# A change to a kernel

A Trainium2 kernel in Tile for eight cores. Each change is traced through the code before it is run; then its result is given, and at the end why.

## The reference

~~~python
import numpy as np
import jax
import jax.numpy as jnp
def _softmax(x, axis=-1):
    return jax.nn.softmax(x, axis=axis)
def _gelu(x):
    return jax.nn.gelu(x, approximate=True)
def _silu(x):
    return jax.nn.silu(x)
def _sigmoid(x):
    return jax.nn.sigmoid(x)
def _layernorm(x, axis=-1, eps=1e-05):
    m = jnp.mean(x, axis=axis, keepdims=True)
    v = jnp.var(x, axis=axis, keepdims=True)
    return (x - m) / jnp.sqrt(v + eps)
def _scatter_add(tgt, idx, src, axis=0):
    return tgt.at[idx].add(src)
def _segment_sum(src, seg, n):
    return jax.ops.segment_sum(src, seg, n)
kernel_name = 'mk_adj_resnorm_d2_adj_r2_0a8c50'
def setup_float32(seed: int=0):
    np.random.seed(seed)
    _w = jnp.asarray
    def _rec_inputs():
        import jax
        import jax.numpy as jnp
        _gk = jax.random.key(0)
        x = -0.0003482 + 1 * jax.random.normal(jax.random.fold_in(_gk, 1), (8, 1024, 512), jnp.float32)
        _a = jax.random.bernoulli(jax.random.fold_in(_gk, 2), 0.00390625, (8, 1024, 1024))
        _a = jnp.logical_or(_a, jnp.swapaxes(_a, -1, -2))
        _a = jnp.logical_or(_a, jnp.eye(1024, dtype=bool))
        _af = _a.astype(jnp.float32)
        _af = _af * jax.random.uniform(jax.random.fold_in(_gk, 3), (8, 1024, 1024), jnp.float32, 0.05, 0.999837)
        adj = _af
        return (x, adj)
    x, adj = _rec_inputs()
    def _L0_gnn_setup():
        import jax, jax.numpy as jnp
        import numpy as np
        B, K, D = (256, 36, 512)
        N_KERNELS = 4
        OUT_DIM = 512
        OUT_PER_KERNEL = OUT_DIM // N_KERNELS
        key = jax.random.key(0)
        k1, k2, k3, k4, k5 = jax.random.split(key, 5)
        neighbourhood_features = jax.random.normal(k1, (B, K, D), dtype=jnp.float32)
        region_relation_weights = jax.random.uniform(k2, (B, K, K), dtype=jnp.float32)
        mean_relation = jax.random.uniform(k3, (N_KERNELS,), dtype=jnp.float32)
        precision_relation = jax.random.uniform(k4, (N_KERNELS,), dtype=jnp.float32)
        bound = 1.0 / np.sqrt(D)
        W = jax.random.uniform(k5, (N_KERNELS, OUT_PER_KERNEL, D), dtype=jnp.float32, minval=-bound, maxval=bound)
        return {'neighbourhood_features': neighbourhood_features, 'region_relation_weights': region_relation_weights, 'mean_relation': mean_relation, 'precision_relation': precision_relation, 'W': W}
    _L0_gnn_all = _L0_gnn_setup()
    _L0_gnn_in = {k: v for k, v in _L0_gnn_all.items() if k in ('mean_relation', 'precision_relation', 'W')}
    del _L0_gnn_all
    def _L1_gnn_setup():
        import jax, jax.numpy as jnp
        import numpy as np
        B, N, H, E = (64, 256, 512, 4)
        BN_EPS = 1e-05
        key = jax.random.key(0)
        ks = jax.random.split(key, 6)
        x = jax.random.normal(ks[0], (B, N, H), dtype=jnp.float32)
        adj = jax.random.uniform(ks[1], (B, N, N), dtype=jnp.float32)
        stdv = 1.0 / np.sqrt(H)
        expert_w = jax.random.uniform(ks[2], (E, H, H), minval=-stdv, maxval=stdv, dtype=jnp.float32)
        r_std = 1.0 / np.sqrt(H)
        router_w = jax.random.uniform(ks[3], (H, E), minval=-r_std, maxval=r_std, dtype=jnp.float32)
        router_b = jax.random.uniform(ks[4], (E,), minval=-r_std, maxval=r_std, dtype=jnp.float32)
        bn_gamma = jnp.ones((E, H), dtype=jnp.float32)
        bn_beta = jnp.zeros((E, H), dtype=jnp.float32)
        return {'x': x, 'adj': adj, 'router_w': router_w, 'router_b': router_b, 'expert_w': expert_w, 'bn_gamma': bn_gamma, 'bn_beta': bn_beta}
    _L1_gnn_all = _L1_gnn_setup()
    _L1_gnn_in = {k: v for k, v in _L1_gnn_all.items() if k in ('router_w', 'router_b', 'expert_w', 'bn_gamma', 'bn_beta')}
    del _L1_gnn_all
    return {'x': x, 'adj': adj, 'L0_gnn_mean_relation': _L0_gnn_in['mean_relation'], 'L0_gnn_precision_relation': _L0_gnn_in['precision_relation'], 'L0_gnn_W': _L0_gnn_in['W'], 'L1_gnn_router_w': _L1_gnn_in['router_w'], 'L1_gnn_router_b': _L1_gnn_in['router_b'], 'L1_gnn_expert_w': _L1_gnn_in['expert_w'], 'L1_gnn_bn_gamma': _L1_gnn_in['bn_gamma'], 'L1_gnn_bn_beta': _L1_gnn_in['bn_beta']}
def reference_float32(x, adj, L0_gnn_mean_relation, L0_gnn_precision_relation, L0_gnn_W, L1_gnn_router_w, L1_gnn_router_b, L1_gnn_expert_w, L1_gnn_bn_gamma, L1_gnn_bn_beta):
    import jax
    import jax.numpy as jnp
    def _L0_gnn_ref(neighbourhood_features, region_relation_weights, mean_relation, precision_relation, W):
        import jax, jax.numpy as jnp
        import numpy as np
        B, K, D = (256, 36, 512)
        N_KERNELS = 4
        OUT_DIM = 512
        OUT_PER_KERNEL = OUT_DIM // N_KERNELS
        b, k, d = neighbourhood_features.shape
        diff = (region_relation_weights[..., None] - mean_relation) ** 2
        w = jnp.exp(-0.5 * diff / (1e-14 + precision_relation ** 2))
        w = w / jnp.sum(w, axis=-1, keepdims=True)
        ws = jnp.sum(w, axis=2)
        weighted = ws[..., None] * neighbourhood_features[:, :, None, :]
        out = jnp.einsum('bknd,nod->bkno', weighted, W)
        return out.reshape(b, k, -1)
    def _L1_gnn_ref(x, adj, router_w, router_b, expert_w, bn_gamma, bn_beta):
        import jax, jax.numpy as jnp
        import numpy as np
        B, N, H, E = (64, 256, 512, 4)
        BN_EPS = 1e-05
        scores = x.mean(axis=1) @ router_w + router_b
        top1 = jnp.argmax(scores, axis=-1)
        n_exp = expert_w.shape[0]
        W = expert_w[top1]
        support = jnp.einsum('bnh,bhk->bnk', x, W)
        out = jnp.einsum('bnm,bmk->bnk', adj, support)
        s = jax.ops.segment_sum(out.sum(axis=1), top1, num_segments=n_exp)
        ss = jax.ops.segment_sum((out * out).sum(axis=1), top1, num_segments=n_exp)
        cnt = jax.ops.segment_sum(jnp.ones_like(top1, dtype=out.dtype), top1, num_segments=n_exp) * out.shape[1]
        cnt = jnp.maximum(cnt, 1.0)[:, None]
        mean = s / cnt
        var = ss / cnt - mean * mean
        m = mean[top1][:, None, :]
        inv = jax.lax.rsqrt(var[top1][:, None, :] + BN_EPS)
        y = (out - m) * inv * bn_gamma[top1][:, None, :] + bn_beta[top1][:, None, :]
        return jax.nn.relu(y)
    x = _layernorm(x + _L0_gnn_ref(x, adj, L0_gnn_mean_relation, L0_gnn_precision_relation, L0_gnn_W), axis=-1)
    x = _layernorm(x + _L1_gnn_ref(x, adj, L1_gnn_router_w, L1_gnn_router_b, L1_gnn_expert_w, L1_gnn_bn_gamma, L1_gnn_bn_beta), axis=-1)
    return x
_drawn_inputs = setup_float32
def setup_float32(seed=0):
    import zlib
    import numpy as np
    out = dict(_drawn_inputs(seed))
    spreads = {'L1_gnn_bn_gamma': (1.0, 0.2), 'L1_gnn_bn_beta': (0.0, 0.1)}
    factors = {}
    for name, (base, spread) in spreads.items():
        noise = np.random.default_rng([zlib.crc32(name.encode()), seed]).standard_normal(out[name].shape)
        drawn = base * np.exp(spread * noise) if base else spread * noise
        out[name] = jnp.asarray(drawn.astype(out[name].dtype))
    for name, factor in factors.items():
        out[name] = (out[name] * factor).astype(out[name].dtype)
    return out
def setup_inputs():
    return {k: jnp.asarray(v).astype(jnp.bfloat16) for k, v in setup_float32(0).items()}
def reference(**inputs):
    out = reference_float32(**{k: v.astype(jnp.float32) for k, v in inputs.items()})
    return jax.tree.map(lambda v: v.astype(jnp.bfloat16), out)
~~~

## The kernel

This version passes the check below.

~~~python
from contextlib import ExitStack
import concourse.bass as bass
import concourse.tile as tile
from concourse import mybir
from concourse.masks import make_identity
from concourse.libnrt import PhysicalAddress
from concourse.replica_groups import (
    get_dma_mask_from_physical,
    logical_to_physical_core_id,
)
BF = mybir.dt.bfloat16
F32 = mybir.dt.float32
I32 = mybir.dt.int32
U16 = mybir.dt.uint16
A = mybir.ActivationFunctionType
OP = mybir.AluOpType
AX = mybir.AxisListType
ET = mybir.EngineType
CORES = ("core_a", "core_b", "hbm")
def input_shard_spec():
    return {"x": (CORES, None, None), "adj": (CORES, None, None)}
def rsqrt_newton(nc, pool, v, y, n, iters, tag):
    t = pool.tile([128, n], F32, name="nr_t" + tag)
    nc.vector.tensor_scalar(y.bitcast(I32), v.bitcast(I32), -0.5, float(0x5F3759DF), op0=OP.mult, op1=OP.add)
    for _ in range(iters):
        nc.vector.tensor_mul(t[:], y, y)
        nc.vector.scalar_tensor_tensor(t[:], t[:], -0.5, v, op0=OP.mult, op1=OP.mult)
        nc.vector.scalar_tensor_tensor(y, t[:], 1.5, y, op0=OP.add, op1=OP.mult)
def kernel(tc, ins, outs):
    nc = tc.nc
    x, adj, out = ins["x"], ins["adj"], outs[0]
    with (
        nc.allow_low_precision("bf16 pipeline"),
        tc.sbuf_pool(name="const", bufs=1) as cp,
        tc.sbuf_pool(name="big", bufs=1) as bp,
        tc.sbuf_pool(name="tiny", bufs=2) as tp,
        tc.psum_pool(name="pd", bufs=2) as pd,
        tc.psum_pool(name="pu", bufs=1) as pup,
        tc.psum_pool(name="ps", bufs=1) as psm,
        tc.psum_pool(name="pm", bufs=4) as pm,
        ExitStack() as ctx,
        ExitStack() as order,
    ):
        adjT = bp.tile([128, 8, 1024], BF, name="adjT")
        wT = cp.tile([128, 4, 512], BF, name="wT")
        xT = bp.tile([128, 4, 1024], BF, name="xT")
        xs = bp.tile([128, 8, 512], BF, name="xs")
        ew = bp.tile([128, 4, 4, 512], BF, name="ew")
        mp = cp.tile([128, 8], BF, name="mp")
        nc.scalar.dma_start(out=mp[:, 0:4], in_=ins["L0_gnn_mean_relation"][:].partition_broadcast(128))
        nc.scalar.dma_start(out=mp[:, 4:8], in_=ins["L0_gnn_precision_relation"][:].partition_broadcast(128))
        def load_adjT(c):
            nc.sync.dma_start_transpose(
                out=adjT[:, :, c * 128 : (c + 1) * 128], in_=adj[0, c * 128 : (c + 1) * 128, :]
            )
        load_adjT(0)
        load_adjT(1)
        nc.sync.dma_start_transpose(out=wT[:], in_=ins["L0_gnn_W"][:, :, :].rearrange("n o d -> (n o) d"))
        nc.sync.dma_start_transpose(out=xT[:, :, 0:512], in_=x[0, 0:512, :])
        nc.sync.dma_start(out=xs[:], in_=x[0, :, :].rearrange("(c p) d -> p c d", p=128))
        load_adjT(2)
        nc.sync.dma_start_transpose(out=xT[:, :, 512:1024], in_=x[0, 512:1024, :])
        for c in range(3, 8):
            load_adjT(c)
        rw = cp.tile([128, 4, 4], BF, name="rw")
        nc.sync.dma_start(out=rw[:], in_=ins["L1_gnn_router_w"][:, :].rearrange("(b p) e -> p b e", p=128))
        rb = cp.tile([128, 4], BF, name="rb")
        nc.sync.dma_start(out=rb[:], in_=ins["L1_gnn_router_b"][:].partition_broadcast(128))
        gbn = cp.tile([32, 128], BF, name="gbn")
        nc.sync.dma_start(out=gbn[0:16, :], in_=ins["L1_gnn_bn_gamma"][:, :].rearrange("e (b p) -> (e b) p", p=128))
        nc.sync.dma_start(out=gbn[16:32, :], in_=ins["L1_gnn_bn_beta"][:, :].rearrange("e (b p) -> (e b) p", p=128))
        for e in range(4):
            nc.sync.dma_start(
                out=ew[:, e], in_=ins["L1_gnn_expert_w"][e, :, :].rearrange("(b p) k -> p b k", p=128)
            )
        ident = cp.tile([128, 128], BF, name="ident")
        make_identity(nc, ident[:])
        identf = cp.tile([128, 128], F32, name="identf")
        make_identity(nc, identf[:])
        ones = cp.tile([128, 1], BF, name="ones")
        nc.gpsimd.memset(ones[:], 1.0)
        onesf = cp.tile([128, 128], F32, name="onesf")
        nc.gpsimd.memset(onesf[:], 1.0)
        eps = cp.tile([128, 1], F32, name="eps")
        nc.gpsimd.memset(eps[:], 1e-5)
        io4 = cp.tile([128, 4], F32, name="io4")
        for e in range(4):
            nc.gpsimd.memset(io4[:, e : e + 1], float(e - 4))
        sc = cp.tile([128, 4], F32, name="sc")
        p2 = cp.tile([128, 4], F32, name="p2")
        nc.vector.tensor_mul(p2[:], mp[:, 4:8], mp[:, 4:8])
        nc.vector.tensor_scalar(p2[:], p2[:], 1e-14, 2.0, op0=OP.add, op1=OP.mult)
        rsqrt_newton(nc, cp, p2[:], sc[:], 4, 3, "sc")
        bi = cp.tile([128, 4], F32, name="bi")
        nc.vector.scalar_tensor_tensor(bi[:], sc[:], -1.0, mp[:, 0:4], op0=OP.mult, op1=OP.mult)
        x1 = bp.tile([128, 8, 512], BF, name="x1")
        xw = bp.tile([128, 8, 4, 128], BF, name="xw")
        pcs = psm.tile([128, 8, 4], F32, name="pcs")
        delta = cp.tile([64, 8], F32, name="delta")
        rwf = cp.tile([128, 4, 5], F32, name="rwf")
        cs5 = cp.tile([128, 5], F32, name="cs5")
        gb = cp.tile([128, 2, 4, 4], F32, name="gb")
        PX = {}
        def make_xw(c):
            px = pm.tile([128, 4, 128], F32, name="pm")
            for d in range(4):
                nc.tensor.matmul(
                    px[:], lhsT=xT[:, d, c * 128 : (c + 1) * 128], rhs=wT[:, d, :], start=(d == 0), stop=(d == 3)
                )
            PX[c] = px
        def evac_xw(c):
            nc.scalar.activation(xw[:, c], PX[c][:], A.Copy)
        def late_constants():
            nc.vector.tensor_reduce(
                delta[:], identf[0:64, 0:64].rearrange("p (r c) -> p c r", c=8), axis=AX.X, op=OP.add
            )
            nc.vector.tensor_scalar(rwf[:, :, 0:4], rw[:].rearrange("p b e -> p e b"), 1.0 / 1024.0, None, op0=OP.mult)
            nc.vector.tensor_scalar(rwf[:, :, 4], rb[:], 1.0 / 128.0, None, op0=OP.mult)
            nc.vector.memset(cs5[:], 1.0)
        order.enter_context(tc.manual_schedule(engines={ET.Activation, ET.DVE, ET.PE, ET.Pool}))
        with tc.sbuf_pool(name="rot", bufs=2) as rp:
            E, S01, S23, Y0, T, MV, Y, NB, PU, DG = ({} for _ in range(10))
            def views(tile, cs, c):
                return tile[..., (c - cs[0]) * 128 : (c - cs[0] + 1) * 128]
            def derf(cs):
                w = 128 * len(cs)
                e = rp.tile([128, 4, 8, w], BF, name="e", bufs=3, padded_shape=[128, 4, 8, 256])
                src = adjT[:, :, cs[0] * 128 : cs[0] * 128 + w]
                for c in cs:
                    E[c] = views(e, cs, c)
                    for d, nm in ((S01, "s01"), (S23, "s23"), (Y0, "y0"), (T, "t")):
                        d[c] = rp.tile([128, 8, 128], BF, name=nm, bufs=3)
                halves = [(0, 4), (4, 8)] if cs == (7,) else [(0, 8)]
                for lo, hi in halves:
                    for n in range(4):
                        nc.scalar.activation(
                            e[:, n, lo:hi], src[:, lo:hi], A.Derivative_Erf, bias=bi[:, n : n + 1], scale=sc[:, n : n + 1]
                        )
                        if cs != (7,) and n == 1:
                            for c in cs:
                                nc.gpsimd.tensor_add(S01[c][:], E[c][:, 0], E[c][:, 1])
                if cs != (7,):
                    for c in cs:
                        nc.gpsimd.tensor_add(S23[c][:], E[c][:, 2], E[c][:, 3])
            def s_add(c, lo=0, hi=8):
                if c == 7:
                    nc.vector.tensor_add(S01[c][:, lo:hi], E[c][:, 0, lo:hi], E[c][:, 1, lo:hi])
                    nc.vector.tensor_add(S01[c][:, lo:hi], S01[c][:, lo:hi], E[c][:, 2, lo:hi])
                    nc.vector.tensor_add(S01[c][:, lo:hi], S01[c][:, lo:hi], E[c][:, 3, lo:hi])
                else:
                    nc.vector.tensor_add(S01[c][:], S01[c][:], S23[c][:])
            def n_y0(c, lo=0, hi=8):
                nc.vector.tensor_scalar(
                    Y0[c][:, lo:hi].bitcast(U16), S01[c][:, lo:hi].bitcast(U16), -1.0, 32499.0, op0=OP.mult, op1=OP.add
                )
            def n_t(c, lo, hi):
                nc.vector.tensor_mul(T[c][:, lo:hi], S01[c][:, lo:hi], Y0[c][:, lo:hi])
            def n_u(c, lo=0, hi=8):
                nc.vector.tensor_scalar(T[c][:, lo:hi], T[c][:, lo:hi], -1.0, 2.0005, op0=OP.mult, op1=OP.add)
            def n_r(c, lo, hi):
                nc.vector.tensor_mul(Y0[c][:, lo:hi], Y0[c][:, lo:hi], T[c][:, lo:hi])
            def diag(c, lo=0, hi=8):
                if lo == 0:
                    DG[c] = pd.tile([128, 4, 128], F32, name="pg")
                for b in range(lo, hi):
                    nc.tensor.matmul(
                        DG[c][:], lhsT=Y0[c][:, b, :], rhs=E[c][:, :, b, :], start=(b == 0), stop=(b == 7)
                    )
            def dmask(c):
                dg = rp.tile([128, 4, 128], BF, name="dg")
                nc.vector.tensor_mul(dg[:], DG[c][:], ident[:].unsqueeze(1).to_broadcast([128, 4, 128]))
                pu = pup.tile([128, 512], F32, name="pu")
                PU[c] = pu
                nc.tensor.matmul(pu[:], lhsT=ident[:], rhs=xs[:, c, :], start=True, stop=False, skip_group_check=True)
                for n in range(4):
                    nc.tensor.matmul(
                        pu[:, n * 128 : (n + 1) * 128], lhsT=dg[:, n], rhs=xw[:, c, n],
                        start=False, stop=(n == 3), skip_group_check=True,
                    )
            def stats(c):
                st = tp.tile([128, 6], F32, name="st")
                MV[c] = tp.tile([128, 2], F32, name="mv")
                nc.vector.bn_stats(st[:], PU[c][:])
                nc.vector.bn_aggr(MV[c][:], st[:])
            def rstd_ops(c):
                v = tp.tile([128, 1], F32, name="v")
                t = tp.tile([128, 1], F32, name="nt")
                y = Y[c] = tp.tile([128, 1], F32, name="y")
                nb = NB[c] = tp.tile([128, 1], F32, name="nb")
                mv = MV[c]
                ops = [
                    lambda: nc.vector.tensor_scalar(v[:], mv[:, 1:2], 1e-5, None, op0=OP.add),
                    lambda: nc.vector.tensor_scalar(
                        y[:].bitcast(I32), v[:].bitcast(I32), -0.5, float(0x5F3759DF), op0=OP.mult, op1=OP.add
                    ),
                ]
                for _ in range(2):
                    ops += [
                        lambda: nc.vector.scalar_tensor_tensor(t[:], y[:], y[:], v[:], op0=OP.mult, op1=OP.mult),
                        lambda: nc.vector.tensor_scalar(t[:], t[:], -0.5, 1.5, op0=OP.mult, op1=OP.add),
                        lambda: nc.vector.tensor_mul(y[:], y[:], t[:]),
                    ]
                ops.append(
                    lambda: nc.vector.scalar_tensor_tensor(nb[:], mv[:, 0:1], -1.0, y[:], op0=OP.mult, op1=OP.mult)
                )
                return ops
            def norm(c):
                nc.scalar.activation(x1[:, c, :], PU[c][:], A.Identity, bias=NB[c][:], scale=Y[c][:])
            def after_norm(c):
                for h in range(4):
                    nc.tensor.matmul(
                        pcs[:, c, h : h + 1], lhsT=x1[:, c, h * 128 : (h + 1) * 128], rhs=ones[:], start=True, stop=True
                    )
                for h in range(4):
                    nc.tensor.matmul(
                        pz0[h][:], lhsT=x1[:, c, h * 128 : (h + 1) * 128], rhs=adjT[:, c, 0:512],
                        start=(c == 0), stop=(c == 7),
                    )
            def step(c):
                ops = []
                def some(k):
                    for _ in range(min(k, len(ops))):
                        ops.pop(0)()
                s_add(c)
                if c >= 2:
                    stats(c - 2)
                n_y0(c)
                if c >= 2:
                    ops += rstd_ops(c - 2)
                some(1)
                n_t(c, 0, 4)
                some(1)
                n_t(c, 4, 8)
                some(1)
                n_u(c, 0, 4)
                some(1)
                n_u(c, 4, 8)
                some(1)
                n_r(c, 0, 4)
                some(1)
                n_r(c, 4, 8)
                some(1)
                if c >= 1:
                    dmask(c - 1)
                some(9)
                diag(c)
            for c in range(4):
                make_xw(c)
            derf((0,))
            derf((1,))
            for c in range(4):
                evac_xw(c)
            for c in range(4, 8):
                make_xw(c)
            step(0)
            derf((2,))
            for c in range(4, 8):
                evac_xw(c)
            pz0 = [pm.tile([128, 512], F32, name="pm") for _ in range(4)]
            step(1)
            derf((3,))
            step(2)
            norm(0)
            after_norm(0)
            derf((4,))
            step(3)
            norm(1)
            after_norm(1)
            derf((5,))
            step(4)
            norm(2)
            after_norm(2)
            derf((6,))
            late_constants()
            step(5)
            norm(3)
            after_norm(3)
            derf((7,))
            nc.scalar.preload_act_table_set("natural_log_exp_and_others")
            step(6)
            norm(4)
            after_norm(4)
            ops = []
            for lo in (0, 4):
                s_add(7, lo, lo + 4)
                if lo == 0:
                    stats(5)
                    ops = rstd_ops(5)
                else:
                    dmask(6)
                for f in (n_y0, n_t, n_u, n_r):
                    f(7, lo, lo + 4)
                    if ops:
                        ops.pop(0)()
                diag(7, lo, lo + 4)
                if lo == 0:
                    while ops:
                        ops.pop(0)()
                    norm(5)
                    after_norm(5)
            for c in (6, 7):
                if c == 7:
                    dmask(7)
                stats(c)
                y = Y[c] = tp.tile([128, 1], F32, name="y")
                nb = NB[c] = tp.tile([128, 1], F32, name="nb")
                nc.scalar.activation(y[:], MV[c][:, 1:2], A.Ln, bias=eps[:])
                nc.scalar.activation(y[:], y[:], A.Exp, scale=-0.5)
                nc.vector.scalar_tensor_tensor(nb[:], MV[c][:, 0:1], -1.0, y[:], op0=OP.mult, op1=OP.mult)
                norm(c)
                after_norm(c)
        lp = ctx.enter_context(tc.sbuf_pool(name="late", bufs=1))
        nc.vector.tensor_reduce(cs5[:, 0:4], pcs[:].rearrange("p c h -> p h c"), axis=AX.X, op=OP.add)
        prod = tp.tile([128, 4, 5], F32, name="prod")
        nc.vector.tensor_mul(prod[:], rwf[:], cs5[:].unsqueeze(1).to_broadcast([128, 4, 5]))
        part = tp.tile([128, 4], F32, name="part")
        nc.vector.tensor_reduce(part[:], prod[:], axis=AX.X, op=OP.add)
        psc = pd.tile([128, 4, 128], F32, name="pg")
        nc.tensor.matmul(psc[:, 0, 0:4], lhsT=onesf[:], rhs=part[:], start=True, stop=True)
        mx = tp.tile([128, 1], F32, name="mx")
        nc.vector.tensor_reduce(mx[:], psc[:, 0, 0:4], axis=AX.X, op=OP.max)
        cand = tp.tile([128, 4], F32, name="cand")
        nc.vector.scalar_tensor_tensor(cand[:], psc[:, 0, 0:4], mx[:], io4[:], op0=OP.is_equal, op1=OP.mult)
        t1 = tp.tile([128, 1], F32, name="t1")
        nc.vector.tensor_reduce(t1[:], cand[:], axis=AX.X, op=OP.min)
        t1i = tp.tile([128, 1], I32, name="t1i")
        nc.vector.tensor_scalar(t1i[:], t1[:], 4.0, None, op0=OP.add)
        oh = cp.tile([128, 4], F32, name="oh")
        nc.vector.tensor_scalar(oh[:], io4[:], t1[:], None, op0=OP.is_equal)
        zT = lp.tile([128, 4, 1024], BF, name="zT")
        oT = lp.tile([128, 4, 1024], BF, name="oT")
        bst = cp.tile([128, 4, 12], F32, name="bst")
        def evac(i, dst, src):
            if i % 2:
                nc.vector.tensor_copy(dst, src)
            else:
                nc.scalar.activation(dst, src, A.Copy)
        for nh in range(2):
            for h in range(4):
                if nh == 0:
                    pz = pz0[h]
                else:
                    pz = pm.tile([128, 512], F32, name="pm")
                    for m in range(8):
                        nc.tensor.matmul(
                            pz[:],
                            lhsT=x1[:, m, h * 128 : (h + 1) * 128],
                            rhs=adjT[:, m, 512:1024],
                            start=(m == 0),
                            stop=(m == 7),
                        )
                evac(h, zT[:, h, nh * 512 : (nh + 1) * 512], pz[:])
        pgb = pd.tile([128, 1024], BF, name="pg")
        nc.tensor.transpose(pgb[:, 0:32], gbn[:], ident[0:32, 0:32])
        nc.vector.tensor_copy(gb[:].rearrange("p g e b -> p (g e b)"), pgb[:, 0:32])
        reg = nc.tensor.value_load(t1i[0:1, 0:1], min_val=0, max_val=3)
        gbs = cp.tile([128, 2, 4], F32, name="gbs")
        gbt = tp.tile([128, 2, 4, 4], F32, name="gbt")
        nc.vector.tensor_mul(
            gbt[:],
            gb[:].rearrange("p g e b -> p g b e"),
            oh[:].unsqueeze(1).unsqueeze(1).to_broadcast([128, 2, 4, 4]),
        )
        nc.vector.tensor_reduce(gbs[:], gbt[:], axis=AX.X, op=OP.add)
        for nh in range(2):
            for k in range(4):
                po = pm.tile([128, 512], F32, name="pm")
                for h in range(4):
                    nc.tensor.matmul(
                        po[:],
                        lhsT=ew[:, bass.ds(reg, 1), h, k * 128 : (k + 1) * 128].rearrange("p e k -> p (e k)"),
                        rhs=zT[:, h, nh * 512 : (nh + 1) * 512],
                        start=(h == 0),
                        stop=(h == 3),
                    )
                nc.vector.bn_stats(bst[:, k, nh * 6 : nh * 6 + 6], po[:])
                nc.scalar.activation(oT[:, k, nh * 512 : (nh + 1) * 512], po[:], A.Copy)
        sts = cp.tile([128, 4, 2], F32, name="sts")
        for k in range(4):
            nc.vector.bn_aggr(sts[:, k, :], bst[:, k, :])
        msq = tp.tile([128, 4], F32, name="msq")
        nc.vector.tensor_mul(msq[:], sts[:, :, 0], sts[:, :, 0])
        nc.vector.tensor_add(sts[:, :, 1], sts[:, :, 1], msq[:])
        pst = pd.tile([128, 4, 128], F32, name="pg")
        nc.tensor.transpose(pst[0:8, 0, :], sts[:].rearrange("p k s -> p (k s)"), identf[:])
        pay = cp.tile([8, 132], F32, name="pay")
        nc.vector.tensor_copy(pay[:, 128:132], oh[0:8, :])
        nc.vector.tensor_copy(pay[:, 0:128], pst[0:8, 0, :])
        recv = lp.tile([64, 132], F32, name="recv")
        with tc.collective(replica_groups=[list(range(8))], shared_outs=[recv[:]], sems=1) as cc:
            inc = cc.remote_dma_broadcast_einops(recv[:], pay[:], remote_sem=cc.sems[0], repeat="R p c -> S (R p) c")
            cc.wait_inc(cc.sems[0], inc, acquire=[recv[:]])
        mt = tp.tile([64, 4], F32, name="mt")
        match = tp.tile([64, 1], F32, name="match")
        nc.vector.scalar_tensor_tensor(
            mt[:], recv[:, 128:132], 1.0, oh[0:64, :], op0=OP.mult, op1=OP.mult, accum_out=match[:]
        )
        sel = tp.tile([64, 9], F32, name="sel")
        nc.vector.tensor_scalar(sel[:, 0:8], delta[:], match[:], None, op0=OP.mult)
        pcnt = psm.tile([128, 8, 4], F32, name="pcs")[:, 0, 0:1]
        nc.tensor.matmul(pcnt, lhsT=onesf[0:64, :], rhs=match[:], start=True, stop=True)
        ptot = pd.tile([128, 4, 128], F32, name="pg")
        nc.tensor.matmul(ptot[:, 0, 0:8], lhsT=recv[:, 0:128], rhs=sel[:, 0:8], start=True, stop=True)
        rc = tp.tile([128, 1], F32, name="rc")
        nc.vector.tensor_scalar(rc[:], pcnt, 0.125, 1.0 / 1024.0, op0=OP.mult, op1=OP.max)
        nc.vector.reciprocal(rc[:], rc[:])
        tot = tp.tile([128, 4, 2], F32, name="tot")
        nc.vector.tensor_scalar(tot[:].rearrange("p k s -> p (k s)"), ptot[:, 0, 0:8], rc[:], None, op0=OP.mult)
        bv = tp.tile([128, 4], F32, name="bv")
        nc.vector.tensor_mul(bv[:], tot[:, :, 0], tot[:, :, 0])
        nc.vector.tensor_sub(bv[:], tot[:, :, 1], bv[:])
        bs = cp.tile([128, 4], F32, name="bs")
        nc.scalar.activation(bs[:], bv[:], A.Ln, bias=eps[:])
        nc.scalar.activation(bs[:], bs[:], A.Exp, scale=-0.5)
        nc.vector.tensor_mul(bs[:], bs[:], gbs[:, 0, :])
        bb = cp.tile([128, 4], F32, name="bb")
        nc.vector.tensor_mul(bb[:], tot[:, :, 0], bs[:])
        nc.vector.tensor_sub(bb[:], gbs[:, 1, :], bb[:])
        yT = lp.tile([128, 4, 1024], BF, name="yT")
        yo = lp.tile([128, 8, 512], BF, name="yo")
        gath = lp.tile([128, 8, 8, 512], BF, name="gath")
        for bl in [(0,), (1,), (2, 3), (4, 5), (6, 7)]:
            w = len(bl)
            lo, hi = bl[0] * 128, (bl[-1] + 1) * 128
            for k in range(4):
                if w == 1 and k % 2:
                    nc.vector.tensor_scalar(
                        yT[:, k, lo:hi], oT[:, k, lo:hi], bs[:, k : k + 1], bb[:, k : k + 1], op0=OP.mult, op1=OP.add
                    )
                    nc.vector.tensor_scalar(yT[:, k, lo:hi], yT[:, k, lo:hi], 0.0, None, op0=OP.max)
                else:
                    nc.scalar.activation(
                        yT[:, k, lo:hi], oT[:, k, lo:hi], A.Relu, bias=bb[:, k : k + 1], scale=bs[:, k : k + 1]
                    )
            fmv = tp.tile([128, w, 2], F32, name="fmv%d" % w)
            prs = []
            for i, b in enumerate(bl):
                pr = pm.tile([128, 512], F32, name="pm")
                nc.tensor.matmul(pr[:], lhsT=ident[:], rhs=x1[:, b, :], start=True, stop=False, skip_group_check=True)
                for k in range(4):
                    nc.tensor.matmul(
                        pr[:, k * 128 : (k + 1) * 128],
                        lhsT=yT[:, k, b * 128 : (b + 1) * 128],
                        rhs=ident[:],
                        start=False,
                        stop=(k == 3),
                        skip_group_check=True,
                    )
                fst = tp.tile([128, 6], F32, name="fst")
                nc.vector.bn_stats(fst[:], pr[:])
                nc.vector.bn_aggr(fmv[:, i, :], fst[:])
                prs.append(pr)
            fy = tp.tile([128, w], F32, name="fy%d" % w)
            nc.scalar.activation(fy[:], fmv[:, :, 1], A.Ln, bias=eps[:])
            nc.scalar.activation(fy[:], fy[:], A.Exp, scale=-0.5)
            fb = tp.tile([128, w], F32, name="fb%d" % w)
            nc.vector.scalar_tensor_tensor(fb[:], fmv[:, :, 0], -1.0, fy[:], op0=OP.mult, op1=OP.mult)
            for i, b in enumerate(bl):
                if i == 0:
                    nc.vector.tensor_scalar(
                        yo[:, b, :], prs[i][:], fy[:, i : i + 1], fb[:, i : i + 1], op0=OP.mult, op1=OP.add
                    )
                else:
                    nc.scalar.activation(
                        yo[:, b, :], prs[i][:], A.Identity, bias=fb[:, i : i + 1], scale=fy[:, i : i + 1]
                    )
        order.close()
        out_v = out[:, :, :].rearrange("r (b p) d -> p r b d", p=128)
        with tc.collective(replica_groups=[list(range(8))], shared_outs=[gath[:]], sems=8) as cc:
            for arm in tc.SwitchCoreId([ET.Pool, ET.SP], n=128):
                rank = arm.logical % 8
                phys = logical_to_physical_core_id(arm.logical - rank, arm.node_id_4)
                if rank == 0:
                    inc = 0
                    for r in range(1, 8):
                        p = logical_to_physical_core_id(arm.logical + r, arm.node_id_4)
                        inc += bin(get_dma_mask_from_physical(p, phys)).count("1")
                    cc.wait_entry_barrier(synchronizes=[gath[:, 0:1]])
                    for b in range(8):
                        cc.wait_inc(cc.sems[b], inc, acquire=[gath[:, 1:8, b, :]])
                    nc.sync.dma_start(out=out_v[:, 0, 0, :], in_=yo[:, 0, :])
                    for b in range(8):
                        if b < 7:
                            nc.sync.dma_start(out=out_v[:, 0, b + 1, :], in_=yo[:, b + 1, :])
                        nc.sync.dma_start(out=out_v[:, 1:8, b, :], in_=gath[:, 1:8, b, :])
                else:
                    pa = PhysicalAddress.from_phys(phys, node_id=arm.node_id_4)
                    mask = get_dma_mask_from_physical(arm.pa.phys, phys)
                    for b in range(8):
                        cc.remote_dma(
                            gath[:, rank, b, :],
                            yo[:, b, :],
                            remote_sem=cc.sems[b],
                            pid=pa.pnc,
                            routing_id=pa.rid,
                            dma_engine_mask=mask,
                        )
~~~

## The check

Each version is built for the chip and then run in the instruction-level simulator with its race detector on. The run must end, and the outputs must be finite and agree with the reference within bounds. A version can fail by a data race, a semaphore race, a deadlock, NaN or inf, wrong values, a read of memory that it has not written, or a refusal by the build. The simulator fills memory that was never written with NaN and refuses most reads of bytes that still belong to an earlier tile. Tile gives a tile its slot at its first write; tiles of one tag take their slots in the order in which the code first writes them, while other ready work may be reordered; a deadlock over slots is found when the kernel is built.

## Change 1, to the kernel above

~~~diff
--- before.py
+++ after.py
@@ -1,3 +1,4 @@
+import math
 from contextlib import ExitStack
 import concourse.bass as bass
 import concourse.tile as tile
@@ -35,8 +36,7 @@
         tc.sbuf_pool(name="big", bufs=1) as bp,
         tc.sbuf_pool(name="tiny", bufs=2) as tp,
         tc.psum_pool(name="pd", bufs=2) as pd,
-        tc.psum_pool(name="pu", bufs=1) as pup,
-        tc.psum_pool(name="ps", bufs=1) as psm,
+        tc.psum_pool(name="pu", bufs=2) as pup,
         tc.psum_pool(name="pm", bufs=4) as pm,
         ExitStack() as ctx,
         ExitStack() as order,
@@ -83,6 +83,8 @@
         nc.gpsimd.memset(onesf[:], 1.0)
         eps = cp.tile([128, 1], F32, name="eps")
         nc.gpsimd.memset(eps[:], 1e-5)
+        lnb = cp.tile([128, 1], F32, name="lnb")
+        nc.gpsimd.memset(lnb[:], 61.0 * math.log(2.0))
         io4 = cp.tile([128, 4], F32, name="io4")
         for e in range(4):
             nc.gpsimd.memset(io4[:, e : e + 1], float(e - 4))
@@ -95,7 +97,6 @@
         nc.vector.scalar_tensor_tensor(bi[:], sc[:], -1.0, mp[:, 0:4], op0=OP.mult, op1=OP.mult)
         x1 = bp.tile([128, 8, 512], BF, name="x1")
         xw = bp.tile([128, 8, 4, 128], BF, name="xw")
-        pcs = psm.tile([128, 8, 4], F32, name="pcs")
         delta = cp.tile([64, 8], F32, name="delta")
         rwf = cp.tile([128, 4, 5], F32, name="rwf")
         cs5 = cp.tile([128, 5], F32, name="cs5")
@@ -122,7 +123,7 @@
             E, S01, S23, Y0, T, MV, Y, NB, PU, DG = ({} for _ in range(10))
             def views(tile, cs, c):
                 return tile[..., (c - cs[0]) * 128 : (c - cs[0] + 1) * 128]
-            def derf(cs):
+            def derf(cs, mid=None):
                 w = 128 * len(cs)
                 e = rp.tile([128, 4, 8, w], BF, name="e", bufs=3, padded_shape=[128, 4, 8, 256])
                 src = adjT[:, :, cs[0] * 128 : cs[0] * 128 + w]
@@ -130,25 +131,24 @@
                     E[c] = views(e, cs, c)
                     for d, nm in ((S01, "s01"), (S23, "s23"), (Y0, "y0"), (T, "t")):
                         d[c] = rp.tile([128, 8, 128], BF, name=nm, bufs=3)
-                halves = [(0, 4), (4, 8)] if cs == (7,) else [(0, 8)]
+                halves = [(0, 8)]
                 for lo, hi in halves:
                     for n in range(4):
                         nc.scalar.activation(
                             e[:, n, lo:hi], src[:, lo:hi], A.Derivative_Erf, bias=bi[:, n : n + 1], scale=sc[:, n : n + 1]
                         )
-                        if cs != (7,) and n == 1:
+                        if n == 1:
                             for c in cs:
                                 nc.gpsimd.tensor_add(S01[c][:], E[c][:, 0], E[c][:, 1])
+                            if mid is not None:
+                                norm(mid)
                 if cs != (7,):
                     for c in cs:
                         nc.gpsimd.tensor_add(S23[c][:], E[c][:, 2], E[c][:, 3])
-            def s_add(c, lo=0, hi=8):
+            def s_add(c):
                 if c == 7:
-                    nc.vector.tensor_add(S01[c][:, lo:hi], E[c][:, 0, lo:hi], E[c][:, 1, lo:hi])
-                    nc.vector.tensor_add(S01[c][:, lo:hi], S01[c][:, lo:hi], E[c][:, 2, lo:hi])
-                    nc.vector.tensor_add(S01[c][:, lo:hi], S01[c][:, lo:hi], E[c][:, 3, lo:hi])
-                else:
-                    nc.vector.tensor_add(S01[c][:], S01[c][:], S23[c][:])
+                    nc.vector.tensor_add(S23[c][:], E[c][:, 2], E[c][:, 3])
+                nc.vector.tensor_add(S01[c][:], S01[c][:], S23[c][:])
             def n_y0(c, lo=0, hi=8):
                 nc.vector.tensor_scalar(
                     Y0[c][:, lo:hi].bitcast(U16), S01[c][:, lo:hi].bitcast(U16), -1.0, 32499.0, op0=OP.mult, op1=OP.add
@@ -206,11 +206,16 @@
                 return ops
             def norm(c):
                 nc.scalar.activation(x1[:, c, :], PU[c][:], A.Identity, bias=NB[c][:], scale=Y[c][:])
+            def colsum(cs):
+                for c in cs:
+                    for h in range(4):
+                        nc.tensor.matmul(
+                            PCS[0][:, h : h + 1], lhsT=x1[:, c, h * 128 : (h + 1) * 128], rhs=ones[:],
+                            start=(c == 0), stop=(c == 7), skip_group_check=True,
+                        )
             def after_norm(c):
-                for h in range(4):
-                    nc.tensor.matmul(
-                        pcs[:, c, h : h + 1], lhsT=x1[:, c, h * 128 : (h + 1) * 128], rhs=ones[:], start=True, stop=True
-                    )
+                if c == 7:
+                    colsum(range(7, 8))
                 for h in range(4):
                     nc.tensor.matmul(
                         pz0[h][:], lhsT=x1[:, c, h * 128 : (h + 1) * 128], rhs=adjT[:, c, 0:512],
@@ -240,6 +245,8 @@
                 some(1)
                 n_r(c, 4, 8)
                 some(1)
+                if c == 6:
+                    s_add(7)
                 if c >= 1:
                     dmask(c - 1)
                 some(9)
@@ -260,57 +267,52 @@
             step(1)
             derf((3,))
             step(2)
-            norm(0)
+            derf((4,), mid=0)
+            step(3)
             after_norm(0)
-            derf((4,))
-            step(3)
-            norm(1)
+            derf((5,), mid=1)
+            step(4)
             after_norm(1)
-            derf((5,))
-            step(4)
-            norm(2)
-            after_norm(2)
-            derf((6,))
+            derf((6,), mid=2)
             late_constants()
             step(5)
-            norm(3)
-            after_norm(3)
-            derf((7,))
+            after_norm(2)
+            derf((7,), mid=3)
             nc.scalar.preload_act_table_set("natural_log_exp_and_others")
             step(6)
-            norm(4)
+            after_norm(3)
+            L7 = rp.tile([128, 8, 128], F32, name="L7", bufs=1)
+            nc.scalar.activation(L7[:], S01[7][:], A.Ln, scale=float(2.0**61))
+            for lo in (0, 4):
+                nc.scalar.activation(
+                    Y0[7][:, lo : lo + 4], L7[:, lo : lo + 4], A.Exp, scale=-1.0, bias=lnb[:]
+                )
+                if lo == 0:
+                    norm(4)
+            stats(5)
+            dmask(6)
+            diag(7)
             after_norm(4)
-            ops = []
-            for lo in (0, 4):
-                s_add(7, lo, lo + 4)
-                if lo == 0:
-                    stats(5)
-                    ops = rstd_ops(5)
-                else:
-                    dmask(6)
-                for f in (n_y0, n_t, n_u, n_r):
-                    f(7, lo, lo + 4)
-                    if ops:
-                        ops.pop(0)()
-                diag(7, lo, lo + 4)
-                if lo == 0:
-                    while ops:
-                        ops.pop(0)()
-                    norm(5)
-                    after_norm(5)
-            for c in (6, 7):
-                if c == 7:
-                    dmask(7)
-                stats(c)
+            def finish(c):
                 y = Y[c] = tp.tile([128, 1], F32, name="y")
                 nb = NB[c] = tp.tile([128, 1], F32, name="nb")
                 nc.scalar.activation(y[:], MV[c][:, 1:2], A.Ln, bias=eps[:])
                 nc.scalar.activation(y[:], y[:], A.Exp, scale=-0.5)
                 nc.vector.scalar_tensor_tensor(nb[:], MV[c][:, 0:1], -1.0, y[:], op0=OP.mult, op1=OP.mult)
                 norm(c)
-                after_norm(c)
+            finish(5)
+            dmask(7)
+            PCS = [pd.tile([128, 4], F32, name="pg", padded_shape=[128, 512])]
+            after_norm(5)
+            stats(6)
+            stats(7)
+            finish(6)
+            finish(7)
+            after_norm(6)
+            colsum(range(7))
+            after_norm(7)
         lp = ctx.enter_context(tc.sbuf_pool(name="late", bufs=1))
-        nc.vector.tensor_reduce(cs5[:, 0:4], pcs[:].rearrange("p c h -> p h c"), axis=AX.X, op=OP.add)
+        nc.vector.tensor_copy(cs5[:, 0:4], PCS[0][:])
         prod = tp.tile([128, 4, 5], F32, name="prod")
         nc.vector.tensor_mul(prod[:], rwf[:], cs5[:].unsqueeze(1).to_broadcast([128, 4, 5]))
         part = tp.tile([128, 4], F32, name="part")
@@ -397,7 +399,7 @@
         )
         sel = tp.tile([64, 9], F32, name="sel")
         nc.vector.tensor_scalar(sel[:, 0:8], delta[:], match[:], None, op0=OP.mult)
-        pcnt = psm.tile([128, 8, 4], F32, name="pcs")[:, 0, 0:1]
+        pcnt = pup.tile([128, 512], F32, name="pu")[:, 0:1]
         nc.tensor.matmul(pcnt, lhsT=onesf[0:64, :], rhs=match[:], start=True, stop=True)
         ptot = pd.tile([128, 4, 128], F32, name="pg")
         nc.tensor.matmul(ptot[:, 0, 0:8], lhsT=recv[:, 0:128], rhs=sel[:, 0:8], start=True, stop=True)
~~~

### Trace

1. The hunks in order:
- `import math`.
- Pools: `pu` goes to 2 bufs and `ps` goes away.
- New constant `lnb` [128,1] F32, set to 61·ln 2.
- The `pcs` tile is removed.
- `derf` gains `mid`, which puts `norm(mid)` after the second Derivative_Erf. Chunk 7 is no longer halved, and Pool now adds E0+E1 for it too.
- `s_add(7)` goes through `S23[7]`.
- New `colsum` accumulates into `PCS[0]` [128,4]. `after_norm` calls it only for c=7.
- `step(6)` calls `s_add(7)`.
- The driver moves each `after_norm` later. Chunk 7's reciprocal becomes Ln then Exp on ScalarE through `L7`. `finish` and `PCS` (tag `pg`, padded to 512) are new.
- `cs5` is copied from `PCS[0]`.
- `pcnt` takes a `pu` tile.

2. PSUM space. `pd` 2, `pu` 2 and `pm` 4 make 8 banks of 2 KiB, exactly the 8 there are. `PCS` padded to 512 F32 is one bank, and `pcnt` uses the `pu` shape. For SBUF, `L7` adds 4096 B to `rot`. `rot` closes before `late` opens, and `late` is larger (`gath` alone is 65536 B), so `L7` does not move the peak.

3. Can the rotation of `pu` lock up? `PU[0]` is written in `step(1)`, `PU[1]` in `step(2)`, `PU[2]` in `step(3)`. `PU[2]` needs `PU[0]` freed by `stats(0)` (`step(2)`) and `norm(0)` (inside `derf((4,), mid=0)`). Both are issued before `step(3)`. `norm(0)` needs `Y[0]` and `NB[0]`, whose last operation is drained by `some(9)` in `step(2)`. At the middle, `PU[5]` in `step(6)` needs `norm(3)` from `derf((7,), mid=3)`, issued earlier. At the end, `PU[6]` needs `norm(4)`, which sits between the two Exps, and `PU[7]` needs `norm(5)` from `finish(5)`, called just before `dmask(7)`. No engine waits on something later in its own order.

4. Tiny tiles with 2 slots. `stats(6)` and `stats(7)` come together: `MV[6]` takes `MV[4]`'s slot and `MV[7]` takes `MV[5]`'s, whose last readers are in `finish(5)`. `Y[6]`/`NB[6]` replace chunk 4's, read by `norm(4)`; `Y[7]`/`NB[7]` replace chunk 5's, read by `norm(5)`. All these reads precede the new writes in code order.

5. Chunk 7's data: who writes it? `S01[7]` is first written by Pool in `derf((7,))` after n=1. `S23[7]` is written by `nc.vector.tensor_add(S23[c][:], E[c][:, 2], E[c][:, 3])` before its read on the next line. `Y0[7]` has both halves written by the Exp loop before `diag(7)`. `T[7]` is never written and never read. `s01`, `s23` and `y0` reuse chunk 4's slots, all consumed by `step(4)`. The removed waits of the half-wise code are replaced by Tile's dependencies on these same tiles.

6. Is the Ln/Exp reciprocal the right number? L = ln(S·2^61), then exp(−L + 61·ln 2) = 1/S. The replaced Newton form also tends to 1/S. S is at most 4·1.128 = 4.51, so S·2^61 is about 2^63.2, well inside fp32. A zero S would give infinity, but the reference's own weight sum would then approach zero as well; the widest of four kernels keeps it positive for entries in [0,1). The preload names `natural_log_exp_and_others`, which by the Trainium skill's ScalarE page holds both functions. Operands are SBUF on ScalarE, with `bias=lnb[:]` a [128,1] fp32 pointer written by Pool. This part is sound.

7. `pg` rotation: `DG[6]`, `DG[7]`, then `PCS`, first written by `colsum(range(7))` on TensorE. It takes `DG[6]`'s bank, read by `dmask(6)`'s multiply, which comes earlier. `psc` is the next `pg` and takes `DG[7]`'s slot, freed by `dmask(7)`. No cycle.

8. The order of the `pz0` accumulation: after_norm 0, 1, 2, 3, 4, 5, 6, 7, so `start=(c == 0)` comes first and `stop=(c == 7)` last. Each `pz0[h]` has its own bank. `x1[:, c]` is written by `norm(c)` before each.

9. `colsum` by hand. The loop is `for c in cs: for h in range(4)`, with `start=(c == 0)`, and all four columns lie in one bank and the same four quadrants. Does a later start disturb an earlier column? The Trainium skill's PSUM page says a `first_mm` matmul clears the written bits over the whole 2 KiB bank on the quadrants it writes, keeping the data.
- c=0, h=0: column 0 overwritten, bit 0 set.
- c=0, h=1: all bits cleared, bit 1 set. h=2 and h=3 do likewise, leaving only bit 3 set.
- c=1, h=0: no start, bit 0 clear, so column 0 is overwritten by chunk 1. The same happens to columns 1 and 2. Column 3 adds.
- c=2 to 7: all four bits set, all add. Chunk 7 comes from `after_norm(7)`.

So columns 0, 1 and 2 hold chunks 1 to 7 only; chunk 0's 128 rows are lost there. `skip_group_check=True` silences the group check. The old `pcs` gave each (c,h) its own column with start and stop both true and summed on VectorE, so cleared bits did no harm there.

10. Does the loss reach the output? `PCS[0]` goes only to `cs5`, then to `prod`, `psc`, `mx` and the one-hot/`t1i` choice of expert. An eighth of the rows is missing over three quarters of the features. A score's data part is about sqrt(512)·(1/32)·0.0255 = 0.018; the loss shifts a score difference by up to roughly 0.008, against a typical top-two gap near 0.02. On each core a flip is possible but not certain. A flip on any of eight cores changes that core's expert matrix, and through the exchanged statistics the other cores of those experts. If no core flips, the error vanishes entirely, since only the argmax is used.

11. `pcnt` writes `pu` column 0 with start and stop true and is read only there. The `cs5` copy reads all four written columns, and `cs5[:, 4]` stays 1.0.

12. Weighing: the slot, space and operand questions closed. One fault is certain, the cleared bits in `colsum`, finite and with no error raised. Whether it shows depends on the argmax margins over eight cores, which the printed lines do not fix. The forecast is wrong values, with a substantial chance that every argmax survives and the version passes.

Verdict before the run: it gives wrong values (chance of passing: 40 in 100).

### Result

The version gave wrong values.

~~~text
AssertionError: relative error 2.565861e-01 > 2e-2
assert 0.2565861049433081 < 0.02
~~~

## Trying a fix

Step 9 of the trace found the fault: the four `start=(c == 0)` matmuls of `colsum` clear one another's written bits. By the path of step 10 this likely flips an expert choice, which gives the relative error 2.565861e-01 against the bound 2e-2.

~~~diff
--- before.py
+++ after.py
@@ -212,5 +212,5 @@
                         nc.tensor.matmul(
                             PCS[0][:, h : h + 1], lhsT=x1[:, c, h * 128 : (h + 1) * 128], rhs=ones[:],
-                            start=(c == 0), stop=(c == 7), skip_group_check=True,
+                            start=(c == 0 and h == 0), stop=(c == 7), skip_group_check=True,
                         )
             def after_norm(c):
~~~

Only the first matmul into `PCS[0]` now clears the bank's bits. Columns 1 to 3 find theirs clear at chunk 0 and overwrite, and chunks 1 to 7 add in all four columns. Tiles, slots and order stay as they are, so there is no new space or deadlock risk. What remains is a second numerical fault hidden behind this one, in chunk 7's Ln/Exp reciprocal or in a close argmax; that seems unlikely. Chance of passing: 91 in 100.

The patched version passed the check.

The pass confirms the cause: with one start in the bank the written bits stay set, all eight chunks reach all four columns, and the wrong values are gone. The patch cures the fault, adds no order and gives up no part of the change. It leaves `skip_group_check=True`, so the group check still does not guard these lines. The run does not show which core's expert choice had flipped, and the patched version was not run on a chip.

## Why change 1 failed

The rule comes from the Trainium skill's PSUM page: a matmul with the first-of-group flag clears the written bits of its whole 2 KiB bank on the quadrants it writes, and keeps the data. Before the change each column of `pcs` was complete after one matmul, and VectorE added the columns, so no cleared bit was needed again. By that page's measurements a chip would lose the same partial sums without an error.

The trace in hindsight. The forecast of wrong values was right, and step 9 decided it. Step 10 has one false number: "shifts a score difference by up to roughly 0.008". By its own model the lost part is sqrt(384)·0.0255·sqrt(128)/1024 = 0.0055 per score, or 0.0078 for a difference. That is one standard deviation and not a bound, so larger shifts, and flips across wider gaps, were possible than step 10 allowed. The two runs settle the open doubt of steps 10 and 12: the loss did reach the output. Step 6's claim that the widest kernel keeps S positive is a guess, since the drawn means and precisions are not printed; the patched version keeps that reciprocal and passes.

To carry over. When accumulation groups share a PSUM bank and any of its 32-partition quadrants, run the loop order by hand. Check that no group's start falls between another group's first and last matmul, and that a group without a start of its own finds its written bits clear, or its columns set to 0, at its first matmul, above all where `skip_group_check=True` is set.
